# Cross-attention block followed by a gated MLP with product-key expert retrieval

A Trainium2 kernel in raw Bass, and a series of changes to it. Each change is traced through the code, then its result is given.

The kernel handles B * T = 4096 tokens as NST = 8 groups of 512. Setup uses the `tmp` buffers of `early` to split the query, output and retrieval weights, the keys and the values into high and low f32r parts, which SP's DMAs store in DRAM scratch. `early.close()` then releases those bytes and the working buffers are allocated over them. For each group `attention` normalises, projects, takes the softmax and forms the retrieval scores, `retrieval` and `spread` turn these into expert weights, and the main loop passes 32 MLP and expert blocks through the three slots of `ring`, accumulating in banks 0 to 3. Order comes from tokens: each compute engine counts the instructions issued through `do` on its own semaphore, each DMA adds 16 to its semaphore, and an instruction waits for the tokens it is given.

## The inputs

The reference program's inputs, by name, type and shape:

~~~text
x: float32 [2, 2048, 512]
ctx_1024: float32 [2, 77, 512]
L0_xattn_Wq: float32 [512, 512]
L0_xattn_bq: float32 [512]
L0_xattn_Wk: float32 [512, 512]
L0_xattn_bk: float32 [512]
L0_xattn_Wv: float32 [512, 512]
L0_xattn_bv: float32 [512]
L0_xattn_Wo: float32 [512, 512]
L0_xattn_bo: float32 [512]
L0_ffn_Wg: float32 [512, 2048]
L0_ffn_bg: float32 [2048]
L0_ffn_Wu: float32 [512, 2048]
L0_ffn_bu: float32 [2048]
L0_ffn_Wd: float32 [2048, 512]
L0_ffn_bd: float32 [512]
L0_ffn_Wq: float32 [512, 512]
L0_ffn_keys: float32 [4, 64, 2, 64]
L0_ffn_down_embed: float32 [2048, 512]
L0_ffn_up_embed: float32 [2048, 512]
~~~

## The kernel

This version passes the check below. Parts that the changes do not touch are left out, as marked.

~~~python
import math
from contextlib import ExitStack
import concourse.bass as bass
from concourse import mybir
B, T, D = 2, 2048, 512
S, NH, E = 77, 16, 32
F = 2048
NEXP, H, NK, TOP = 2048, 4, 64, 8
P = 128
EPS = 1e-5
KD = D // P
FB = F // P
EB = NEXP // P
IB = P // NK
ST = 512
TT = ST // P
NST = B * T // ST
HG = P // E
SW = HG * S
NS = NH * S
NC = -(-NS // P)
PAIRS = [(c, g) for g in range(KD) for c in range((g * SW) // P, ((g + 1) * SW - 1) // P + 1)]
NV = len(PAIRS) * P
NX = NEXP // NK
RING = 3
ATT_PACE, RET_PACE = 1.0, 1.35
MIX = "MM" + 5 * "EEM" + 3 * "MME" + 3 * "ME"
LEAD = 8
SECOND = 4 * D
SLOT = SECOND + 2 * D
FAR = -3.0e38
class Engine:
    def __init__(self, engine, sem):
        self.engine, self.sem, self.count, self.seen = engine, sem, 0, {}
    def wait(self, *tokens):
        for t in tokens:
            if t is None:
                continue
            sem, value = t
            if self.seen.get(id(sem), 0) < value:
                self.seen[id(sem)] = value
                self.engine.wait_ge(sem, value)
    def do(self, make, *tokens):
        self.wait(*tokens)
        self.count += 1
        make(self.engine).then_inc(self.sem, 1)
        return (self.sem, self.count)
    def quiet(self, make, *tokens):
        self.wait(*tokens)
        make(self.engine)
    def last(self):
        return (self.sem, self.count) if self.count else None
class Dma:
    def __init__(self, sem):
        self.sem, self.count = sem, 0
    def start(self, eng, out, in_, *tokens):
        eng.wait(*tokens)
        self.count += 16
        eng.engine.dma_start(out, in_).then_inc(self.sem, 16)
        return (self.sem, self.count)
def program(nc, x, ctx_in, aWq, abq, aWk, abk, aWv, abv, aWo, abo,
            Wg, bg, Wu, bu, Wd, bd, rWq, rkeys, down, up, out):
    f32, f32r, bf16 = mybir.dt.float32, mybir.dt.float32r, mybir.dt.bfloat16
    ALU, ACT, AX = mybir.AluOpType, mybir.ActivationFunctionType, mybir.AxisListType
    stack = ExitStack()
    with stack:
        def sb(name, shape, dt=f32):
            return stack.enter_context(nc.sbuf_tensor(name, shape, dt))
        def sem(name):
            return stack.enter_context(nc.semaphore(name))
        PE, DVE = Engine(nc.tensor, sem("s_tensor")), Engine(nc.vector, sem("s_vector"))
        ACTE, POOL = Engine(nc.scalar, sem("s_scalar")), Engine(nc.gpsimd, sem("s_pool"))
        SP = Engine(nc.sync, None)
        def dma(name):
            return Dma(sem(name))
        bank = [stack.enter_context(nc.psum_tensor(f"bank{i}", [P, 512], f32)) for i in range(8)]
        bank_free = [[] for _ in range(8)]
        def f(ap):
            return ap.bitcast(f32)
        def take_bank(*banks):
            for b in banks:
                PE.wait(*bank_free[b])
                bank_free[b] = []
        def mm(o, l, r, first, final, loose=False):
            PE.quiet(lambda e: e.matmul(o, l, r, start=first, stop=final, skip_group_check=loose))
        def mm_end(o, l, r, first, final, *tokens, loose=False):
            return PE.do(lambda e: e.matmul(o, l, r, start=first, stop=final, skip_group_check=loose), *tokens)
        def three(o, lH, lL, rH, rL, first, final, loose=False):
            mm(o, lH, rH, first, False, loose=loose)
            mm(o, lH, rL, False, False, loose=loose)
            return mm_end(o, lL, rH, False, final, loose=loose)
        def flip(b, col, src, *tokens, rows=P, cols=P):
            return PE.do(lambda e: e.transpose(bank[b][0:cols, col:col + rows], src, ident[0:rows, 0:rows]),
                         *tokens)
        def part(src, high, low, *tokens, col=None):
            if col is None:
                th = ACTE.do(lambda e: e.activation(high, src, ACT.Copy), *tokens)
                tl = DVE.do(lambda e: e.tensor_tensor(low, src, f(high), ALU.subtract), th)
            else:
                th = ACTE.do(lambda e: e.activation(high, src, ACT.Identity, bias=col), *tokens)
                tl = DVE.do(lambda e: e.scalar_tensor_tensor(low, src, col, f(high), ALU.add, ALU.subtract), th)
            return th, tl
        kv_dram = nc.dram_tensor("kv_scratch", (B, P, 2 * NS + 2 * NV), f32).ap()
        wq_dram = nc.dram_tensor("wq_scratch", (KD, P, 2, KD, P), f32).ap()
        wo_dram = nc.dram_tensor("wo_scratch", (P, 2 * KD * D), f32).ap()
        w2_dram = nc.dram_tensor("w2_scratch", (P, 2 * KD * D), f32).ap()
        mlp_dram = nc.dram_tensor("mlp_scratch", (FB, P, SLOT), f32).ap()
        exp_dram = nc.dram_tensor("expert_scratch", (EB, P, 4 * D), f32).ap()
        x1_dram = nc.dram_tensor("x1_scratch", (2, P, TT, D), f32).ap()
        ident = sb("ident", [P, P])
        bias_col = sb("bias_col", [P, 2 * KD + 2 * FB])
        bo_row, bd_row = sb("bo_row", [P, D]), sb("bd_row", [P, D])
        iota = sb("iota", [P, NK, TOP], bf16)
        bound = sb("bound", [P, 1])
        t_id0 = POOL.do(lambda e: e.memset(ident[:, :], 0.0))
        t_id = POOL.do(lambda e: e.affine_select(out=ident[:, :], in_=ident[:, :], compare_op=ALU.not_equal,
                                                 fill=1.0, base=0, pattern=[[-1, P]], channel_multiplier=1), t_id0)
        POOL.do(lambda e: e.iota(iota[:, :, :], pattern=[[1, NK], [0, TOP]], base=0, channel_multiplier=0,
                                 allow_small_or_imprecise_dtypes=True))
        POOL.do(lambda e: e.memset(bound[:, :], (TOP - 0.5) * math.log(2.0)))
        xt = sb("xt", [P, TT, D])
        early = ExitStack()
        def tmp(name, shape, dt=f32):
            return early.enter_context(nc.sbuf_tensor(name, shape, dt))
        d_const, d_kv, d_image = dma("s_const"), dma("s_kv"), dma("s_image")
        d_pieces, d_ctx, d_keys = dma("s_pieces"), dma("s_ctx"), dma("s_keys")
        mats = {"k": aWk, "v": aWv, "q": aWq, "o": aWo, "2": rWq}
        wraw = {n: tmp(f"raw_{n}", [P, KD, D]) for n in mats}
        d_mat = {n: dma(f"s_raw_{n}") for n in mats}
        braw = tmp("braw", [P, P])
        bv_row = tmp("bv_row", [P, D])
        craw = tmp("craw", [P, B, D])
        t_c = d_ctx.start(SP, craw[0:S, :, :], ctx_in.rearrange("b s d -> s b d"))
        d_x = dma("s_x")
        x_v = x.rearrange("b (s t p) d -> (b s) p t d", t=TT, p=P)
        t_mat = {"k": d_mat["k"].start(SP, wraw["k"][:, :, :], aWk.rearrange("(k p) n -> p k n", p=P))}
        nb = 2 * KD + 2 * FB
        at = 0
        for src, n in ((abq, KD), (abk, KD), (bg, FB), (bu, FB)):
            d_const.start(SP, braw[at:at + n, :], src.rearrange("(n p) -> n p", p=P))
            at += n
        for dst, src in ((bo_row, abo), (bd_row, bd), (bv_row, abv)):
            t_b = d_const.start(SP, dst[:, :], src.unsqueeze(0).to_broadcast([P, D]))
        for n in ("v", "q", "o", "2"):
            t_mat[n] = d_mat[n].start(SP, wraw[n][:, :, :], mats[n].rearrange("(k p) n -> p k n", p=P))
        x_sent = {0: d_x.start(SP, xt[:, :, :], x_v[0])}
        kblk = tmp("kblk", [P, KD * P])
        keyT = tmp("keyT", [P, KD * P])
        rqT = tmp("rqT", [P, 2, KD * P])
        wkvT = tmp("wkvT", [P, 2, KD, D])
        cT = tmp("cT", [P, B, KD * S])
        vrow = tmp("vrow", [P, B, D])
        kbd = tmp("kbd", [P, NS])
        vexp = tmp("vexp", [P, NV])
        kbdH, kbdL = tmp("kbdH", [P, NS], f32r), tmp("kbdL", [P, NS], f32r)
        vexH, vexL = tmp("vexH", [P, NV], f32r), tmp("vexL", [P, NV], f32r)
        image = {n: (tmp(f"img{n}H", [P, KD, D], f32r), tmp(f"img{n}L", [P, KD, D], f32r)) for n in ("q", "o", "2")}
        t_kz = DVE.do(lambda e: e.memset(kblk[:, :], 0.0))
        t_f = flip(7, 0, braw[0:nb, :], t_b, t_id, rows=nb, cols=P)
        t_bias = DVE.do(lambda e: e.tensor_copy(bias_col[:, :], bank[7][:, 0:nb]), t_f)
        bank_free[7] = [t_bias]
        bq_c = [bias_col[:, k:k + 1] for k in range(KD)]
        bk_c = [bias_col[:, KD + k:KD + k + 1] for k in range(KD)]
        bg_c = [bias_col[:, 2 * KD + k:2 * KD + k + 1] for k in range(FB)]
        bu_c = [bias_col[:, 2 * KD + FB + k:2 * KD + FB + k + 1] for k in range(FB)]
        for q in range(KD):
            for r in range(2):
                p_, h = (2 * q + r) // H, (2 * q + r) % H
                t_kp = d_keys.start(SP, kblk[r * NK:(r + 1) * NK, q * P + r * NK:q * P + (r + 1) * NK],
                                    rkeys[h, :, p_, :], t_kz)
        for w, n in enumerate(("k", "v")):
            for k in range(KD):
# ... lines 173 to 175 left out
                if k % 2:
                    t_w = ACTE.do(lambda e: e.activation(wkvT[:, w, k, :], bank[k][:, :], ACT.Copy), t_f)
                else:
                    t_w = t_w0 = DVE.do(lambda e: e.tensor_copy(wkvT[:, w, k, :], bank[k][:, :]), t_f)
                bank_free[k] = [t_w]
            t_wT = [t_w, t_w0]
        for b_ in range(B):
# ... lines 183 to 188 left out
            take_bank(5)
            PE.wait(*t_wT)
            for k in range(KD):
                t_v = mm_end(bank[5][0:S, :], c3[:, k, :], wkvT[:, 1, k, :], k == 0, k == KD - 1, t_cT)
# ... lines 193 to 195 left out
            for h in range(NH):
                r = h * S
                while r < (h + 1) * S:
# ... lines 199 to 203 left out
                    r += n
            t_k0 = DVE.do(lambda e: e.memset(kbd[:, :], 0.0), ACTE.last())
            for g in range(KD):
                b = 6 + g % 2
# ... lines 208 to 210 left out
                for r in range(HG):
                    rows = slice(r * E, (r + 1) * E)
                    col = g * SW + r * S
                    t_kb = DVE.do(lambda e: e.tensor_scalar(
                        kbd[rows, col:col + S], bank[b][rows, 0:S], bk_c[g][rows, :], None, ALU.add), t_k, t_k0)
                bank_free[b] = [t_kb]
            t_saved = (d_kv.sem, d_kv.count) if b_ else None
            DVE.wait(t_saved)
            th, tl = part(kbd[:, :], kbdH[:, :], kbdL[:, :], t_kb, t_saved)
            o = 0
            for src in (kbdH, kbdL):
                d_kv.start(SP, kv_dram[b_, :, o:o + NS], f(src[:, :]), th, tl)
                o += NS
            th, tl = part(vexp[:, :], vexH[:, :], vexL[:, :], t_p)
            for src in (vexH, vexL):
                t_kv_saved = d_kv.start(SP, kv_dram[b_, :, o:o + NV], f(src[:, :]), th, tl)
                o += NV
        take_bank(4)
        for q in range(KD):
            t_f = flip(4, q * P, kblk[:, q * P:(q + 1) * P], t_kp)
        t_keyT = DVE.do(lambda e: e.tensor_copy(keyT[:, :], bank[4][:, :]), t_f)
        bank_free[4] = [t_keyT]
        for n in ("q", "o", "2"):
            imgH, imgL = image[n]
            for k in range(KD):
                b = k
                take_bank(b)
                if n != "2":
                    for r in range(KD):
                        t_f = flip(b, r * P, wraw[n][:, r, k * P:(k + 1) * P], t_mat[n])
                else:
                    bb = 4 + k % 2
                    take_bank(bb)
                    for q in range(KD):
                        t_f = flip(bb, q * P, wraw[n][:, k, q * P:(q + 1) * P], t_mat[n])
                    t_r = DVE.do(lambda e: e.tensor_copy(rqT[:, k % 2, :], bank[bb][:, :]), t_f)
                    bank_free[bb] = [t_r]
                    for q in range(KD):
                        c = slice(q * P, (q + 1) * P)
                        t_f = mm_end(bank[b][:, c], rqT[:, k % 2, c], keyT[:, c], True, True, t_r, t_keyT)
                th, tl = part(bank[b][:, :], imgH[:, k, :], imgL[:, k, :], t_f)
                bank_free[b] = [th, tl]
            for i, src in enumerate((imgH, imgL)):
                if n == "q":
                    for g in range(KD):
                        t_image = d_image.start(SP, wq_dram[g, :, i, :, :], f(src[:, :, g * P:(g + 1) * P]), th, tl)
                else:
                    dst = wo_dram if n == "o" else w2_dram
                    t_image = d_image.start(SP, dst[:, i * KD * D:(i + 1) * KD * D],
                                            f(src[:, :, :]).rearrange("p k n -> p (k n)"), th, tl)
        everyone = [PE.last(), DVE.last(), ACTE.last(), POOL.last(), t_image, t_kv_saved]
        for e in (PE, DVE, ACTE, POOL, SP):
            e.wait(*everyone)
        early.close()
        ROOM = [2 * KD * ST, 2 * KD * ST, 4 * ST]
        with ExitStack() as plain:
            z_plain0, z_plain1, narrow_plain = (
                plain.enter_context(nc.sbuf_tensor(f"plain{i}", [P, n], f32)) for i, n in enumerate(ROOM))
        z_plain = [z_plain0, z_plain1]
        z_room = [sb(f"zT{i}", [P, ROOM[i]], f32r) for i in range(2)]
        narrow = sb("narrow", [P, ROOM[2]], f32r)
        ring = [sb(f"ring{i}", [P, SLOT], f32r) for i in range(RING)]
        raw = [sb(f"raw{i}", [P, D]) for i in range(2)]
        keysH, keysL = sb("keysH", [P, NS], f32r), sb("keysL", [P, NS], f32r)
        valsH, valsL = sb("valsH", [P, NV], f32r), sb("valsL", [P, NV], f32r)
        zTs = [tuple(z[:, o:o + KD * ST].rearrange("p (k t) -> p k t", k=KD) for o in (0, KD * ST)) for z in z_room]
        wide = sb("wide", [P, 2 * KD * ST], f32r)
        qH = wide[:, 0:KD * ST].rearrange("p (k t) -> p k t", k=KD)
        qL = wide[:, KD * ST:2 * KD * ST].rearrange("p (k t) -> p k t", k=KD)
        turned = [(narrow[:, 2 * c * ST:(2 * c + 1) * ST], narrow[:, (2 * c + 1) * ST:(2 * c + 2) * ST]) for c in range(2)]
        sims = [narrow_plain[:, t * D:(t + 1) * D] for t in range(TT)]
        last_probs = sb("last_probs", [P, NS])
        zn = sb("zn", [P, D])
        result = [sb(f"result{i}", [P, D]) for i in range(2)] + raw
        gate = [sb(f"gate{i}", [P, ST]) for i in range(2)]
        hidH = [sb(f"hid{i}H", [P, ST], f32r) for i in range(2)]
        hidL = [sb(f"hid{i}L", [P, ST], f32r) for i in range(2)]
        dense = [sb(f"dense{i}", [P, TT * P]) for i in range(2)]
# ... lines 289 to 297 left out
        std, rstd = sb("std", [P, TT]), sb("rstd", [P, TT])
        mx, den, rden = (sb(n, [P, NH]) for n in ("mx", "den", "rden"))
        HT, HC = H * TOP, H * TOP * TOP
        assert 2 * H * TOP * NX == H * TOP * NK
# ... lines 302 to 311 left out
        NB = FB + EB
        MLP, EXPERT = 0, 1
# ... lines 314 to 341 left out
        def send_raw():
            n = len(raw_sent)
            if n < len(raw_order):
                for dst, src in raw_order[n]:
                    t_sent = d_raw[n % 2].start(SP, dst(raw[n % 2]), src, *raw_free[n % 2])
                raw_sent.append(t_sent)
        def make_slot(n):
# ... lines 349 to 352 left out
            for c in range(firsts_ + 1):
# ... lines 354 to 357 left out
                free = [slot_free[s], made.get(n - RING)]
                DVE.wait(*free)
                if not mlp and c == 0:
                    b = 5
# ... lines 362 to 367 left out
                else:
# ... lines 369 to 371 left out
                    raw_free[r % 2] = [th, tl]
                tokens += [th, tl]
                send_raw()
                if c < firsts_:
                    yield
            slot_ready[n] = second_ready[n] = tokens
            dst = mlp_dram[j] if mlp else exp_dram[j]
            o = 2 * firsts_ * D
            d_save[s].start(SP, dst[:, 0:o], f(ring[s][:, 0:o]), *tokens)
            t_written[order[n]] = made[n] = d_save[s].start(SP, dst[:, o:o + 2 * D], f(ring[s][:, SECOND:SLOT]), *tokens)
        making = []
        def make_piece():
            if making and next(making[0], "done") == "done":
                making.pop(0)
        def fill_first(n, t_free):
            if NB <= n < NB * NST:
                s, (kind, j) = n % RING, order[n]
                src, o = (mlp_dram[j], 4 * D) if kind == MLP else (exp_dram[j], 2 * D)
                slot_ready[n] = [d_ring[s].start(SP, f(ring[s][:, 0:o]), src[:, 0:o],
                                                 t_free, t_written[order[n]], made.get(n - RING))]
        def fill_second(n):
            if n < NB:
                making.append(make_slot(n))
            elif n < NB * NST:
                s, (kind, j) = n % RING, order[n]
                src, o = (mlp_dram[j], 4 * D) if kind == MLP else (exp_dram[j], 2 * D)
                second_ready[n] = [d_second[s].start(SP, f(ring[s][:, SECOND:SLOT]), src[:, o:o + 2 * D],
                                                     slot_free[s], t_written[order[n]], made.get(n - RING))]
        out_v = out.rearrange("b (s t p) d -> (b s) p t d", t=TT, p=P)
        d_x1 = dma("s_x1")
        d_wq = [dma(f"s_wq{i}") for i in range(2)]
        d_wide = dma("s_wide")
        d_res = [dma(f"s_res{i}") for i in range(TT)]
        d_out = [dma(f"s_out{i}") for i in range(TT)]
        x1_saved, retrieved, spread_done = {}, {}, {}
        stats_used, zn_used = [[], []], [None, None]
        def statistics(t, *tokens):
            ts = DVE.do(lambda e: e.bn_stats(stats[:, t % 2, :], xt[:, t, :]), *tokens, *stats_used[t % 2])
            tm = DVE.do(lambda e: e.bn_aggr(mv[:, t, :], stats[:, t % 2, :]), ts, zn_used[0])
            stats_used[t % 2] = [tm]
            return tm
        def normalise(zT, tm, t_z, row, t_row):
            te = DVE.do(lambda e: e.tensor_scalar(std[:, :], mv[:, :, 1], EPS, None, ALU.add), tm, zn_used[0])
            tq = ACTE.do(lambda e: e.activation(std[:, :], std[:, :], ACT.Sqrt), te)
            yield
            t_std = DVE.do(lambda e: e.reciprocal(rstd[:, :], std[:, :]), tq)
            def centre(t):
                tz = zn_used[0] = DVE.do(lambda e: e.tensor_scalar(
                    zn[:, :], xt[:, t, :], mv[:, t, 0:1], rstd[:, t:t + 1], ALU.subtract, ALU.mult), t_std, zn_used[1])
                t_row.append(POOL.do(lambda e: e.tensor_tensor(xt[:, t, :], xt[:, t, :], row[:, :], ALU.add), tz))
                return tz
            tz = centre(0)
# ... lines 424 to 438 left out
        def save_x1(i):
            x1_saved[i] = d_x1.start(SP, x1_dram[i % 2], xt[:, :, :], *attended[i][2])
        def send_x(i):
            x_sent[i] = d_x.start(SP, xt[:, :, :], x_v[i], x1_saved.get(i - 1), zn_used[0])
        def attention(i):
# ... lines 444 to 451 left out
            def send_wq(g):
                c = (g % 2) * 2 * KD * P
                return d_wq[g % 2].start(SP, f(narrow[:, c:c + 2 * KD * P]),
                                         wq_dram[g].rearrange("p a k n -> p (a k n)"), PE.last(), sims_taken[0])
# ... lines 456 to 465 left out
            for g in range(KD):
                b = 6 + g % 2
                take_bank(b)
                PE.wait(*t_z, t_wq[g])
                c = (g % 2) * 2 * KD * P
                for k in range(KD):
# ... lines 472 to 474 left out
                th, tl = part(bank[b][:, :], qH[:, g, :], qL[:, g, :], t_q, col=bq_c[g])
                bank_free[b] = [th, tl]
                t_qs = [th, tl]
                if g + 2 < KD:
                    t_wq[g + 2] = send_wq(g + 2)
                yield
            probs = [z_plain[i % 2][:, t * NS:(t + 1) * NS] for t in range(TT - 1)] + [last_probs[:, :]]
            def scores(t, half):
                tok = slice(t * P, (t + 1) * P)
                for g in (2 * half, 2 * half + 1):
                    b = 6 + g % 2
                    take_bank(b)
                    PE.wait(*t_qs, t_kv)
                    c = slice(g * SW, (g + 1) * SW)
                    t_s = three(bank[b][:, 0:SW], qH[:, g, tok], qL[:, g, tok], keysH[:, c], keysL[:, c], True, True)
                    v = bank[b][:, 0:SW].rearrange("p (h s) -> p h s", h=HG)
                    hs = slice(g * HG, (g + 1) * HG)
                    t_m = DVE.do(lambda e: e.tensor_reduce(mx[:, hs], v, AX.X, ALU.max), t_s, mx_used[0])
                    mx_used[0] = t_d = DVE.do(lambda e: e.tensor_tensor(
                        probs[t][:, c].rearrange("p (h s) -> p h s", h=HG), v,
                        mx[:, hs].unsqueeze(2).to_broadcast([P, HG, S]), ALU.subtract), t_m)
                    bank_free[b] = [t_d]
                return t_d
            def weigh(t, t_d):
                p3 = probs[t].rearrange("p (h s) -> p h s", h=NH)
                yield
                t_e = ACTE.do(lambda e: e.activation(probs[t], probs[t], ACT.Exp, scale=E ** -0.5), t_d)
                yield
                t_n = DVE.do(lambda e: e.tensor_reduce(den[:, :], p3, AX.X, ALU.add), t_e, den_used[0])
                t_r = den_used[0] = DVE.do(lambda e: e.reciprocal(rden[:, :], den[:, :]), t_n, rden_used[0])
                rden_used[0] = (DVE if t == TT - 1 else POOL).do(lambda e: e.tensor_tensor(
                    p3, p3, rden[:, :].unsqueeze(2).to_broadcast([P, NH, S]), ALU.mult), t_r)
                t_probs.append(rden_used[0])
            t_probs, weighing = [], iter(())
            for t in range(TT):
                scores(t, 0)
                next(weighing, None)
                yield
                t_d = scores(t, 1)
                next(weighing, None)
                weighing = weigh(t, t_d)
                next(weighing)
                yield
# ... lines 518 to 520 left out
            def turn(c):
                n = min(P, NS - c * P)
                take_bank(7)
                for t in range(TT):
                    t_f = flip(7, t * P, probs[t][:, c * P:c * P + n], t_probs[t], cols=n)
                hi, lo = turned[c % 2]
                th, tl = part(bank[7][0:n, :], hi[0:n, :], lo[0:n, :], t_f)
                bank_free[7] = [th, tl]
                return [th, tl]
            yield
            t_turned = {0: turn(0)}
            t_att = {}
            for m, (c, g) in enumerate(PAIRS):
# ... lines 534 to 537 left out
                if first:
                    take_bank(6)
                PE.wait(*t_turned[c])
                n = min(P, NS - c * P)
                v = slice(m * P, (m + 1) * P)
# ... lines 543 to 553 left out
            for t in range(TT):
                tok = slice(t * P, (t + 1) * P)
                b = 6 + t % 2
                take_bank(b)
                PE.wait(*t_att[KD - 1], t_w)
                for k in range(KD):
                    t_y = three(bank[b][:, :], qH[:, k, tok], qL[:, k, tok], wo[:, k * D:(k + 1) * D],
                                wo[:, (KD + k) * D:(KD + k + 1) * D], k == 0, k == KD - 1)
                t_x1 = DVE.do(lambda e: e.tensor_tensor(xt[:, t, :], bank[b][:, :], xt[:, t, :], ALU.add), t_y, t_bo[t])
                bank_free[b] = [t_x1]
                tm = statistics(t, t_x1)
                yield
            t_w = d_wide.start(SP, f(wide[:, :]), w2_dram, PE.last())
            t_z2, t_bd = [], []
            for _ in normalise(zT, tm, t_z2, bd_row, t_bd):
                yield
            t_sim = []
            for t in range(TT):
                tok = slice(t * P, (t + 1) * P)
                b = 6 + t % 2
                take_bank(b)
                PE.wait(*t_z2[t], t_w)
                for k in range(KD):
                    t_y = three(bank[b][:, :], zT[0][:, k, tok], zT[1][:, k, tok], wide[:, k * D:(k + 1) * D],
                                wide[:, (KD + k) * D:(KD + k + 1) * D], k == 0, k == KD - 1)
                t_c = ACTE.do(lambda e: e.activation(sims[t], bank[b][:, :], ACT.Copy), t_y)
                bank_free[b] = [t_c]
                t_sim.append(t_c)
                yield
            attended[i] = (t_sim, t_z2, t_bd)
        mx_used, den_used, rden_used = [None], [None], [None]
        attended, sims_taken = {}, [None]
        def retrieval(i, t):
            V = DVE.do
            i_ = i % 2
            first, second = firsts[i_][:, t, :], seconds[i_][:, t, :]
            code = codes[i_][:, t, :].rearrange("p (h j i) -> p h j i", h=H, i=IB)
            bound_i = bounds[i_][:, t, :]
            t_sim = attended[i][0][t]
            sim = sims[t].rearrange("p (g n) -> p g n", g=2 * H)
            top3 = top[:, :].rearrange("p (g n) -> p g n", g=2 * H)
            for half in range(2):
                gs = range(half * H, (half + 1) * H)
# ... lines 597 to 602 left out
            t5 = V(lambda e: e.tensor_tensor(
                first.rearrange("p (h n) -> p h n", h=H), sim[:, 0:H, 0:NX],
                top3[:, 0:H, 0:1].to_broadcast([P, H, NX]), ALU.subtract), t1, *spread_done.get(i - 2, []))
            t5 = V(lambda e: e.tensor_tensor(
                second.rearrange("p (h n) -> p h n", h=H), sim[:, H:2 * H, :],
# ... lines 608 to 679 left out
        def spread(i, eb):
            i_ = i % 2
            def shaped(a):
                return a[:, :].rearrange("p (t j i) -> p t j i", t=TT, i=IB)
            def by_first(a, h):
                o = h * NX + eb * IB
                return a[i_][:, :, o:o + IB].unsqueeze(2).to_broadcast([P, TT, NK, IB])
            def by_second(h):
                return seconds[i_][:, :, h * NK:(h + 1) * NK].unsqueeze(3).to_broadcast([P, TT, NK, IB])
            def slot(h):
                return 0 if h < H // 2 else 1 + (h - H // 2) * 2 + eb % 2
            def mask(h):
                code = codes[i_][:, :, h * NK * IB:(h + 1) * NK * IB].rearrange("p t (j i) -> p t j i", i=IB)
                return DVE.do(lambda e: e.tensor_tensor(shaped(kept[slot(h)]), code, by_first(bounds, h), ALU.is_gt),
                              *retrieved[i], kept_free[slot(h)])
# ... lines 695 to 714 left out
            for h, k in zip(on_pool, k_pool):
                kp = POOL.do(lambda e: e.tensor_tensor(g4, shaped(kept[slot(h)]), by_first(firsts, h), ALU.mult), k, kp)
                kept_free[slot(h)] = kp
                kp = POOL.do(lambda e: e.tensor_tensor(g4, g4, by_second(h), ALU.mult), kp)
                kp = POOL.do(lambda e: e.tensor_tensor(d4, d4, g4, ALU.add), kp, k0)
            dense_ready[i, eb] = kp
            if eb == EB - 1:
                spread_done[i] = [kp, DVE.last()]
        def all_weights():
            for i in range(NST):
                for eb in range(EB):
                    while experts_done[0] < i * EB + eb - 1 or len(retrieved.get(i, [])) < 5 * TT:
                        yield
                    for _ in spread(i, eb):
                        yield
        def background():
# ... lines 731 to 733 left out
            for i in range(1, NST):
                for _ in attention(i):
                    yield ATT_PACE if i > 1 else 0.85
                for t in range(TT):
                    for _ in retrieval(i, t):
                        yield RET_PACE if i > 1 else 0.9
                    if t == 0:
                        save_x1(i)
                    if t == 1 and i + 1 < NST:
                        send_x(i + 1)
                while current[0] < i:
                    yield 1.0
        for n in range(RING):
            fill_second(n)
        for n, _ in enumerate(attention(0)):
            if n in (0, 1):
                send_raw()
            elif n % 3 == 0:
                make_piece()
        save_x1(0)
        send_x(1)
        def project(i, n, m, ready):
            nb_ = n % NB
            if nb_ == 0:
                take_bank(*range(TT))
            PE.wait(*ready, *second_ready.pop(n))
            wH, wL = (ring[n % RING][:, o:o + D] for o in (SECOND, SECOND + D))
            for t in range(TT):
                tok = slice(t * P, (t + 1) * P)
                k = three(bank[t][:, :], hidH[m][:, tok], hidL[m][:, tok], wH, wL, nb_ == 0, nb_ == NB - 1)
            slot_free[n % RING] = k
            fill_second(n + RING)
            if nb_ == NB - 1:
                finish(i, k)
        def send_back(i):
            for t in range(TT):
                t_back[t] = d_res[t].start(SP, result[t][:, :], x1_dram[i % 2, :, t, :], x1_saved[i],
                                           (d_out[t].sem, d_out[t].count), *(raw_free[t - 2] if t >= 2 else ()))
        def finish(i, k):
            for t in range(TT):
                r = result[t]
                t_r = DVE.do(lambda e: e.tensor_tensor(r[:, :], bank[t][:, :], r[:, :], ALU.add), k, t_back[t])
                bank_free[t] = [t_r]
                d_out[t].start(SP, out_v[i][:, t, :], r[:, :], t_r)
        t_back = [None] * TT
        experts_done, current, spent = [0], [0], [0.0]
        weights, beside = all_weights(), background()
        def aside(n):
            make_piece()
            for _ in range(2 if n < NB else 1):
                next(weights, None)
            spent[0] -= 1.0
            while spent[0] < 0.0:
                spent[0] += next(beside, 1.0)
        later = None
        for n in range(NST * NB):
# ... lines 790 to 794 left out
            if nb_ == 0:
                current[0] = i
                while i not in attended:
                    next(beside)
                PE.wait(*(tok for z in attended[i][1] for tok in z))
            if nb_ == NB - 1:
                send_back(i)
            while n not in slot_ready:
                make_piece()
            take_bank(4)
            PE.wait(*slot_ready.pop(n))
            low = (2 if kind == MLP else 1) * D
            for k in range(KD):
# ... lines 808 to 810 left out
            if kind == MLP:
# ... lines 812 to 814 left out
                for k in range(KD):
                    c = D + k * P
                    t_g = three(bank[5][:, :], w[:, c:c + P], w[:, low + c:low + c + P],
                                zT[0][:, k, :], zT[1][:, k, :], k == 0, k == KD - 1)
                fill_first(n + RING, t_g)
                t_h = DVE.do(lambda e: e.scalar_tensor_tensor(gate[m][:, :], bank[5][:, :], bu_c[j], gate[m][:, :],
                                                              ALU.add, ALU.mult), t_g, t_s)
            else:
                t_s = ACTE.do(lambda e: e.activation(gate[m][:, :], bank[4][:, :], ACT.Silu), t_g0)
                fill_first(n + RING, t_g0)
                aside(n)
                while (i, j) not in dense_ready:
                    next(weights)
                take_bank(5)
# ... lines 829 to 832 left out
                t_h = DVE.do(lambda e: e.tensor_tensor(gate[m][:, :], bank[5][:, :], gate[m][:, :], ALU.mult), t_g, t_s)
            bank_free[4], bank_free[5] = [t_s], [t_h]
            t_hi = ACTE.do(lambda e: e.activation(hidH[m][:, :], gate[m][:, :], ACT.Copy), t_h)
            aside(n)
            t_lo = DVE.do(lambda e: e.tensor_tensor(hidL[m][:, :], gate[m][:, :], f(hidH[m][:, :]), ALU.subtract), t_hi)
            ready = (t_hi, t_lo)
            if later:
                project(*later)
            aside(n)
            later = (i, n, m, ready)
            aside(n)
        project(*later)
        for d in (*d_out, *d_save, d_kv, d_image, d_x1):
            SP.wait((d.sem, d.count))
_INS = ["x", "ctx_1024", "L0_xattn_Wq", "L0_xattn_bq", "L0_xattn_Wk", "L0_xattn_bk", "L0_xattn_Wv", "L0_xattn_bv",
        "L0_xattn_Wo", "L0_xattn_bo", "L0_ffn_Wg", "L0_ffn_bg", "L0_ffn_Wu", "L0_ffn_bu", "L0_ffn_Wd", "L0_ffn_bd",
        "L0_ffn_Wq", "L0_ffn_keys", "L0_ffn_down_embed", "L0_ffn_up_embed"]
def kernel(**inputs):
    import numpy as np
    import concourse.bacc as bacc
    from concourse.bass_utils import run_bass_kernel_spmd
    nc = bacc.Bacc("TRN2", target_bir_lowering=False, num_devices=1)
    arrays, args = {}, []
    for name in _INS:
        a = np.ascontiguousarray(inputs[name])
        arrays[f"in_{name}"] = a
        args.append(nc.dram_tensor(f"in_{name}", a.shape, mybir.dt.from_np(a.dtype), kind="ExternalInput").ap())
    args.append(nc.dram_tensor("out_0", (B, T, D), mybir.dt.float32, kind="ExternalOutput").ap())
# ... lines 861 to 864 left out
~~~

## The check

Each version is built for the chip and then run in the instruction-level simulator with its race detector on. The run must end, and the outputs must be finite and agree with the reference within bounds. A version can fail by a data race (a PSUM bank conflict among them), a semaphore race, a deadlock, NaN or inf, wrong values, a read of memory that it has not written, or a refusal by the build. The simulator fills memory that was never written with NaN and refuses most reads of bytes that still belong to an earlier tile.

## Change 1, to the kernel above

~~~diff
--- before.py
+++ after.py
@@ -259,8 +259,9 @@
                     t_image = d_image.start(SP, dst[:, i * KD * D:(i + 1) * KD * D],
                                             f(src[:, :, :]).rearrange("p k n -> p (k n)"), th, tl)
         everyone = [PE.last(), DVE.last(), ACTE.last(), POOL.last(), t_image, t_kv_saved]
-        for e in (PE, DVE, ACTE, POOL, SP):
-            e.wait(*everyone)
+        for e in (PE, DVE, ACTE, POOL):
+            e.wait(*everyone[:4])
+        SP.wait(*everyone)
         early.close()
         ROOM = [2 * KD * ST, 2 * KD * ST, 4 * ST]
         with ExitStack() as plain:
@@ -748,7 +749,7 @@
         for n, _ in enumerate(attention(0)):
             if n in (0, 1):
                 send_raw()
-            elif n % 3 == 0:
+            elif n > 12 and n % 3 == 0:
                 make_piece()
         save_x1(0)
         send_x(1)
~~~

The change makes only SP wait for `t_image` and `t_kv_saved` before `early.close()`, leaving the compute engines to wait for each other, and starts `make_piece` in `attention(0)` after step 12. Two things are to be checked: whether no compute engine overwrites the early image, key or value buffers before their DMAs have read them, and whether every `make_slot` write to `ring` follows SP's wait.

`part` writes the images with ACTE and DVE, and SP's DMAs then read them; "q" takes 2 * KD = 8. `everyone[:4]` holds only the last tokens of PE, DVE, ACTE and POOL. These show that the images were written, not that a DMA has read them. Buffers are stacked in order, which `z_room` relies on to reuse the bytes of `plain`. The `tmp` tensors in front of `imgqL` total 121,696 bytes per partition, so it ends at 129,888. The `sb` tensors from `z_room` through `last_probs` total 126,400, so `zn` takes 126,400 to 128,448, inside `imgqL`.

DVE first writes `zn` in `centre(0)`, behind `t_std` and `zn_used[1]`, which starts as `None`. `t_std` leads back through `tq` and `te` to `tm`, all compute tokens. The load of `xt` was issued before the image DMAs and proves nothing about them. DVE can overwrite `imgqL` while a DMA reads it.

`make_slot` calls `send_raw`, whose loads SP issues after its wait, but that does not hold back `zn`.

Verdict: it fails with a data race.

Result: the version failed with a data race.

~~~text
RaceCondition: Single-core race (core 0)
WRITE(zn) without proper synchronization with prior op READ(imgqL) that updates s_image to 80, but this WRITE only waited on s_image >= 0. The prior op is SDMA packets on HWDGE queue of SP (qSPDynamicHW) engines 0,1,2,3,4,5,6,7,8,9,10,11,12,13,14,15 (#84 on engine 0).
Prior Instruction I-386 :  SP DMACopy out=[dt.float32@wq_scratch_set+512:[[1024, 128], [128, 4], [1, 128]]] in=[dt.float32@imgqL_set:[[2048, 128], [512, 4], [1, 128]]] queue=qSPDynamicHW mode=Copy oob_is_err=True cce_op=AluOpType.bypass single_packet=False ant_dge_precooked=True  update:S[s_image]+=16
[cut]
~~~

## Change 2, to the kernel above

~~~diff
--- before.py
+++ after.py
@@ -230,6 +230,7 @@
             t_f = flip(4, q * P, kblk[:, q * P:(q + 1) * P], t_kp)
         t_keyT = DVE.do(lambda e: e.tensor_copy(keyT[:, :], bank[4][:, :]), t_f)
         bank_free[4] = [t_keyT]
+        t_images = []
         for n in ("q", "o", "2"):
             imgH, imgL = image[n]
             for k in range(KD):
@@ -258,9 +259,11 @@
                     dst = wo_dram if n == "o" else w2_dram
                     t_image = d_image.start(SP, dst[:, i * KD * D:(i + 1) * KD * D],
                                             f(src[:, :, :]).rearrange("p k n -> p (k n)"), th, tl)
+            t_images.append(t_image)
         everyone = [PE.last(), DVE.last(), ACTE.last(), POOL.last(), t_image, t_kv_saved]
-        for e in (PE, DVE, ACTE, POOL, SP):
-            e.wait(*everyone)
+        for e in (PE, DVE, ACTE, POOL):
+            e.wait(*everyone[:4], t_images[1], t_kv_saved)
+        SP.wait(*everyone)
         early.close()
         ROOM = [2 * KD * ST, 2 * KD * ST, 4 * ST]
         with ExitStack() as plain:
@@ -748,7 +751,7 @@
         for n, _ in enumerate(attention(0)):
             if n in (0, 1):
                 send_raw()
-            elif n % 3 == 0:
+            elif n > 12 and n % 3 == 0:
                 make_piece()
         save_x1(0)
         send_x(1)
~~~

The change makes the compute engines wait for `t_images[1]` instead of the last image token, leaves the full wait to SP, and starts `make_piece` later. Two things are to be checked: whether the count in `t_images[1]` on the shared `d_image` semaphore proves that the "q" and "o" images have been read, and whether no compute engine overwrites the "2" image before its DMAs have read it.

All three images share `d_image`, and each DMA adds 16. "q" issues 2 * KD = 8 DMAs and brings the count to 128. "o" issues 2, so `t_images[1]` carries 160, and "2" issues 2 more, up to 192. A compute engine reaches its wait for 160 after `everyone[:4]`, which covers the last `part` of "2". SP's "2" DMAs need just those `th, tl`, so nothing holds them back until the wait has passed.

Twelve DMAs can thus feed a threshold of ten. The Trainium skill's DMA page states that completion is not FIFO per issuing engine, and that DMAs in flight on one semaphore fill each other's count. One "2" DMA and nine of the other ten also give 160, with a "q" DMA still reading. The token does not prove that "q" and "o" have been read.

At the second place only `SP.wait(*everyone)` asks for the full 192. The ambiguous wait stands in front of every write that the compute engines make to the released bytes, so it is met first.

Verdict: it fails with a semaphore race.

Result: the version failed with a semaphore race.

~~~text
SemaphoreRace: DVE (I-538) waits for semaphore $106 s_image >= 160, which can be met by SP (I-382) (incremented it to 16), SP (I-383) (incremented it to 32), SP (I-384) (incremented it to 48), SP (I-385) (incremented it to 64), SP (I-386) (incremented it to 80), SP (I-387) (incremented it to 96), SP (I-388) (incremented it to 112), SP (I-389) (incremented it to 128), SP (I-433) (incremented it to 144), SP (I-434) (incremented it to 160) and also by SP (I-383) (incremented it to 32), SP (I-384) (incremented it to 48), SP (I-385) (incremented it to 64), SP (I-386) (incremented it to 80), SP (I-387) (incremented it to 96), SP (I-388) (incremented it to 112), SP (I-389) (incremented it to 128), SP (I-433) (incremented it to 144), SP (I-434) (incremented it to 160), SP (I-503) (incremented it to 176): on hardware the wait may pass after either.
~~~

## Change 3, to the kernel above

~~~diff
--- before.py
+++ after.py
@@ -500,9 +500,9 @@
                 yield
                 t_e = ACTE.do(lambda e: e.activation(probs[t], probs[t], ACT.Exp, scale=E ** -0.5), t_d)
                 yield
-                t_n = DVE.do(lambda e: e.tensor_reduce(den[:, :], p3, AX.X, ALU.add), t_e, den_used[0])
-                t_r = den_used[0] = DVE.do(lambda e: e.reciprocal(rden[:, :], den[:, :]), t_n, rden_used[0])
-                rden_used[0] = (DVE if t == TT - 1 else POOL).do(lambda e: e.tensor_tensor(
+                t_n = DVE.do(lambda e: e.tensor_reduce(den[:, :], p3, AX.X, ALU.add), t_e, rden_used[0])
+                t_r = DVE.do(lambda e: e.reciprocal(rden[:, :], den[:, :]), t_n)
+                rden_used[0] = POOL.do(lambda e: e.tensor_tensor(
                     p3, p3, rden[:, :].unsqueeze(2).to_broadcast([P, NH, S]), ALU.mult), t_r)
                 t_probs.append(rden_used[0])
             t_probs, weighing = [], iter(())
@@ -581,7 +581,7 @@
                 t_sim.append(t_c)
                 yield
             attended[i] = (t_sim, t_z2, t_bd)
-        mx_used, den_used, rden_used = [None], [None], [None]
+        mx_used, rden_used = [None], [None]
         attended, sims_taken = {}, [None]
         def retrieval(i, t):
             V = DVE.do
~~~

The change moves the last tile's softmax multiply to POOL, drops `den_used`, and makes the `tensor_reduce` into `den` wait for `rden_used[0]`. Two things are to be checked: whether that one wait orders the new writes of `den` and `rden` after the earlier `reciprocal` and multiply have read them, and whether every reader of `last_probs` waits for the POOL multiply through `t_probs`.

`weigh` emits, per tile, the reduce into `den`, the `reciprocal` from `den` into `rden`, and POOL's multiply, which reads `rden`. The multiply waits for `t_r`, so its token is reached only after that `reciprocal` has finished reading `den`. The next tile's reduce waits for this token in `rden_used[0]`, so its write of `den` follows the earlier read. The next `reciprocal` waits for `t_n`, behind the same wait, so its write of `rden` follows POOL's read. The list is created outside `attention`, so the chain carries on from one group to the next.

For t = 3, `probs[t]` is `last_probs`. POOL's multiply follows `t_r`, `t_n` and `t_e` in turn, so the Exp and the reduce are done with the tile. Each `weigh` appends its token in tile order, and `turn` passes `t_probs[t]` to every `flip`, so PE reads `last_probs` after POOL has written it. The next group's subtract into `last_probs` waits, through `t_m` and `t_s`, for a PE token newer than these flips. Both multiply operands lie in SBUF, which POOL can reach. Every token names an instruction emitted earlier, so no circle of waits arises.

Verdict: it passes the check.

Result: the version passed the check.

## Change 4, on top of change 3

~~~diff
--- before.py
+++ after.py
@@ -118,7 +118,6 @@
         POOL.do(lambda e: e.iota(iota[:, :, :], pattern=[[1, NK], [0, TOP]], base=0, channel_multiplier=0,
                                  allow_small_or_imprecise_dtypes=True))
         POOL.do(lambda e: e.memset(bound[:, :], (TOP - 0.5) * math.log(2.0)))
-        xt = sb("xt", [P, TT, D])
         early = ExitStack()
         def tmp(name, shape, dt=f32):
             return early.enter_context(nc.sbuf_tensor(name, shape, dt))
@@ -131,8 +130,6 @@
         bv_row = tmp("bv_row", [P, D])
         craw = tmp("craw", [P, B, D])
         t_c = d_ctx.start(SP, craw[0:S, :, :], ctx_in.rearrange("b s d -> s b d"))
-        d_x = dma("s_x")
-        x_v = x.rearrange("b (s t p) d -> (b s) p t d", t=TT, p=P)
         t_mat = {"k": d_mat["k"].start(SP, wraw["k"][:, :, :], aWk.rearrange("(k p) n -> p k n", p=P))}
         nb = 2 * KD + 2 * FB
         at = 0
@@ -143,7 +140,6 @@
             t_b = d_const.start(SP, dst[:, :], src.unsqueeze(0).to_broadcast([P, D]))
         for n in ("v", "q", "o", "2"):
             t_mat[n] = d_mat[n].start(SP, wraw[n][:, :, :], mats[n].rearrange("(k p) n -> p k n", p=P))
-        x_sent = {0: d_x.start(SP, xt[:, :, :], x_v[0])}
         kblk = tmp("kblk", [P, KD * P])
         keyT = tmp("keyT", [P, KD * P])
         rqT = tmp("rqT", [P, 2, KD * P])
@@ -154,7 +150,7 @@
         vexp = tmp("vexp", [P, NV])
         kbdH, kbdL = tmp("kbdH", [P, NS], f32r), tmp("kbdL", [P, NS], f32r)
         vexH, vexL = tmp("vexH", [P, NV], f32r), tmp("vexL", [P, NV], f32r)
-        image = {n: (tmp(f"img{n}H", [P, KD, D], f32r), tmp(f"img{n}L", [P, KD, D], f32r)) for n in ("q", "o", "2")}
+        imgH, imgL = tmp("imgH", [P, KD, D], f32r), tmp("imgL", [P, KD, D], f32r)
         t_kz = DVE.do(lambda e: e.memset(kblk[:, :], 0.0))
         t_f = flip(7, 0, braw[0:nb, :], t_b, t_id, rows=nb, cols=P)
         t_bias = DVE.do(lambda e: e.tensor_copy(bias_col[:, :], bank[7][:, 0:nb]), t_f)
@@ -230,8 +226,10 @@
             t_f = flip(4, q * P, kblk[:, q * P:(q + 1) * P], t_kp)
         t_keyT = DVE.do(lambda e: e.tensor_copy(keyT[:, :], bank[4][:, :]), t_f)
         bank_free[4] = [t_keyT]
+        t_image = None
         for n in ("q", "o", "2"):
-            imgH, imgL = image[n]
+            DVE.wait(t_image)
+            ACTE.wait(t_image)
             for k in range(KD):
                 b = k
                 take_bank(b)
@@ -273,6 +271,7 @@
         raw = [sb(f"raw{i}", [P, D]) for i in range(2)]
         keysH, keysL = sb("keysH", [P, NS], f32r), sb("keysL", [P, NS], f32r)
         valsH, valsL = sb("valsH", [P, NV], f32r), sb("valsL", [P, NV], f32r)
+        xt = sb("xt", [P, TT, D])
         zTs = [tuple(z[:, o:o + KD * ST].rearrange("p (k t) -> p k t", k=KD) for o in (0, KD * ST)) for z in z_room]
         wide = sb("wide", [P, 2 * KD * ST], f32r)
         qH = wide[:, 0:KD * ST].rearrange("p (k t) -> p k t", k=KD)
@@ -397,13 +396,14 @@
                 src, o = (mlp_dram[j], 4 * D) if kind == MLP else (exp_dram[j], 2 * D)
                 second_ready[n] = [d_second[s].start(SP, f(ring[s][:, SECOND:SLOT]), src[:, o:o + 2 * D],
                                                      slot_free[s], t_written[order[n]], made.get(n - RING))]
+        x_v = x.rearrange("b (s t p) d -> (b s) p t d", t=TT, p=P)
         out_v = out.rearrange("b (s t p) d -> (b s) p t d", t=TT, p=P)
-        d_x1 = dma("s_x1")
+        d_x, d_x1 = dma("s_x"), dma("s_x1")
         d_wq = [dma(f"s_wq{i}") for i in range(2)]
         d_wide = dma("s_wide")
         d_res = [dma(f"s_res{i}") for i in range(TT)]
         d_out = [dma(f"s_out{i}") for i in range(TT)]
-        x1_saved, retrieved, spread_done = {}, {}, {}
+        x_sent, x1_saved, retrieved, spread_done = {}, {}, {}, {}
         stats_used, zn_used = [[], []], [None, None]
         def statistics(t, *tokens):
             ts = DVE.do(lambda e: e.bn_stats(stats[:, t % 2, :], xt[:, t, :]), *tokens, *stats_used[t % 2])
@@ -500,9 +500,9 @@
                 yield
                 t_e = ACTE.do(lambda e: e.activation(probs[t], probs[t], ACT.Exp, scale=E ** -0.5), t_d)
                 yield
-                t_n = DVE.do(lambda e: e.tensor_reduce(den[:, :], p3, AX.X, ALU.add), t_e, rden_used[0])
-                t_r = DVE.do(lambda e: e.reciprocal(rden[:, :], den[:, :]), t_n)
-                rden_used[0] = POOL.do(lambda e: e.tensor_tensor(
+                t_n = DVE.do(lambda e: e.tensor_reduce(den[:, :], p3, AX.X, ALU.add), t_e)
+                t_r = DVE.do(lambda e: e.reciprocal(rden[:, :], den[:, :]), t_n, rden_used[0])
+                rden_used[0] = (DVE if t == TT - 1 else POOL).do(lambda e: e.tensor_tensor(
                     p3, p3, rden[:, :].unsqueeze(2).to_broadcast([P, NH, S]), ALU.mult), t_r)
                 t_probs.append(rden_used[0])
             t_probs, weighing = [], iter(())
@@ -743,13 +743,14 @@
                         send_x(i + 1)
                 while current[0] < i:
                     yield 1.0
-        for n in range(RING):
-            fill_second(n)
+        send_x(0)
         for n, _ in enumerate(attention(0)):
             if n in (0, 1):
                 send_raw()
-            elif n % 3 == 0:
-                make_piece()
+            elif n % 4 == 0 and n // 4 <= RING:
+                fill_second(n // 4 - 1)
+                while making:
+                    make_piece()
         save_x1(0)
         send_x(1)
         def project(i, n, m, ready):
~~~

The change allocates and loads `xt` after setup, shares one `imgH`/`imgL` pair, spreads `fill_second` through `attention(0)`, restores DVE's last multiply, and leaves the `den` reduction waiting only for `t_e`. Two things are to be checked: whether each image's DMAs have read `imgH` and `imgL` before the next image overwrites them, and whether each `tensor_reduce` into `den` is ordered after the previous `reciprocal` read it.

In `part` ACTE writes `imgH` and DVE writes `imgL`; both engines wait for `t_image` before the next image. That token is 8 * 16 = 128 after "q" and 160 after "o". SP cannot issue the next image's DMAs before its `th, tl`, which follow these waits, so each value is the complete sum and the pair is safe.

For `den`, loop step t emits `scores(t, 0)`, the Exp of tile t - 1, `scores(t, 1)`, then that tile's reduce, `reciprocal` and multiply. Up to tile 2, a `scores` call stands between one `reciprocal` and the next reduce; its subtract waits for `t_m`, a DVE token newer than that `reciprocal`.

After tile 2's `reciprocal` the loop has no `scores` left. Tile 3's reduce waits only for `t_e`, whose Exp waited for a `t_d` older than tile 2's reduce. `weigh` itself last made DVE wait for `t_n`, one instruction short of that `reciprocal`. The Trainium skill's VectorE page calls DRAIN no data-visibility fence. Tile 3's reduce overwrites `den` unordered with tile 2's read.

Verdict: it fails with a data race.

Result: the version failed with a data race.

~~~text
RaceCondition: Single-core race (core 0)
WRITE(den) without proper synchronization with prior op READ(den) which is DVE instruction #127, but this WRITE is only synchronized with DVE instructions through #126.
Prior Instruction I-934 : DVE Reciprocal wait:S[s_pool]>=19 out=[dt.float32@rden_set:[[16, 128], [1, 16]]] in=[dt.float32@den_set:[[16, 128], [1, 16]]]  update:S[s_vector]++1
Current Instruction I-940 : DVE TensorReduce wait:S[s_scalar]>=42 out=[dt.float32@den_set:[[16, 128], [1, 16]]] in=[dt.float32@last_probs_set:[[1232, 128], [77, 16], [1, 77]]] op=AluOpType.add axis=AxisListType.X  update:S[s_vector]++1
~~~
